# Redundant score matmuls added to the tensor engine's lead-in phases of the self and cross attention

A Trainium2 kernel in raw Bass, reviewed for correctness before it was run.

## The reference

~~~python
import numpy as np
import jax
import jax.numpy as jnp
def _softmax(x, axis=-1):
    return jax.nn.softmax(x, axis=axis)
def _gelu(x):
    return jax.nn.gelu(x, approximate=True)
def _silu(x):
    return jax.nn.silu(x)
def _sigmoid(x):
    return jax.nn.sigmoid(x)
def _layernorm(x, axis=-1, eps=1e-05):
    m = jnp.mean(x, axis=axis, keepdims=True)
    v = jnp.var(x, axis=axis, keepdims=True)
    return (x - m) / jnp.sqrt(v + eps)
def _scatter_add(tgt, idx, src, axis=0):
    return tgt.at[idx].add(src)
def _segment_sum(src, seg, n):
    return jax.ops.segment_sum(src, seg, n)
kernel_name = 'mk_xattn_seq_d2_seqx_r4_44d6f7'
def setup_inputs(seed: int=0):
    np.random.seed(seed)
    _w = jnp.asarray
    def _rec_inputs():
        import jax
        import jax.numpy as jnp
        _rk = jax.random.key(seed)
        x = -0.0001548 + 1 * jax.random.normal(jax.random.fold_in(_rk, 1), (2, 512, 320), jnp.float32)
        _lenS = 512 - jax.random.randint(jax.random.fold_in(_rk, 7), (2,), 0, max(1, 512 // 4) + 1, jnp.int32)
        _lenS2 = 1024 - jax.random.randint(jax.random.fold_in(_rk, 8), (2,), 0, max(1, 1024 // 4) + 1, jnp.int32)
        _ctx_768P = jax.random.normal(jax.random.fold_in(_rk, 11), (2, 16, 192), jnp.float32)
        _ctx_768c = jax.random.dirichlet(jax.random.fold_in(_rk, 511), 0.3 * jnp.ones((16,), jnp.float32), (2, 1024))
        _ctx_768t = jnp.einsum('bsk,bkd->bsd', _ctx_768c, _ctx_768P)
        _ctx_768t = _ctx_768t * jax.lax.rsqrt(jnp.mean(jnp.square(_ctx_768t)) + 1e-12) * 0.953939
        ctx_768 = 0.00141353 + 0.998943 * (_ctx_768t + 0.3 * jax.random.normal(jax.random.fold_in(_rk, 611), (2, 1024, 192), jnp.float32))
        return (x, ctx_768)
    x, ctx_768 = _rec_inputs()
    def _L0_xattn_setup():
        import jax, jax.numpy as jnp
        import numpy as np
        HEADS = 8
        NUM_TOKENS = 4
        CROSS_ATTENTION_DIM = 192
        def _mha(q, k, v, heads=HEADS):
            B, Sq, H = q.shape
            Sk = k.shape[1]
            d = H // heads
            qh = q.reshape(B, Sq, heads, d).transpose(0, 2, 1, 3)
            kh = k.reshape(B, Sk, heads, d).transpose(0, 2, 1, 3)
            vh = v.reshape(B, Sk, heads, d).transpose(0, 2, 1, 3)
            scores = jnp.einsum('bhqd,bhkd->bhqk', qh, kh) * jnp.asarray(d, q.dtype) ** (-0.5)
            probs = jax.nn.softmax(scores, axis=-1)
            out = jnp.einsum('bhqk,bhkd->bhqd', probs, vh)
            return out.transpose(0, 2, 1, 3).reshape(B, Sq, H)
        key = jax.random.key(seed)
        ks = jax.random.split(key, 10)
        B, S, H, CAD, T = (4, 256, 320, CROSS_ATTENTION_DIM, NUM_TOKENS)
        sc = 0.02
        return {'hidden_states': jax.random.normal(ks[0], (B, S, H), jnp.float32), 'encoder_hidden_states': jax.random.normal(ks[1], (B, 77 + T, CAD), jnp.float32), 'Wq': jax.random.normal(ks[2], (H, H), jnp.float32) * sc, 'Wk': jax.random.normal(ks[3], (CAD, H), jnp.float32) * sc, 'Wv': jax.random.normal(ks[4], (CAD, H), jnp.float32) * sc, 'Wq_ca': jax.random.normal(ks[5], (T, H), jnp.float32) * sc, 'Wk_ca': jax.random.normal(ks[6], (CAD, H), jnp.float32) * sc, 'Wv_ca': jax.random.normal(ks[7], (CAD, H), jnp.float32) * sc, 'Wout': jax.random.normal(ks[8], (H, H), jnp.float32) * sc, 'b_out': jnp.zeros((H,), jnp.float32)}
    _L0_xattn_all = _L0_xattn_setup()
    _L0_xattn_in = {k: v for k, v in _L0_xattn_all.items() if k in ('Wq', 'Wk', 'Wv', 'Wq_ca', 'Wk_ca', 'Wv_ca', 'Wout', 'b_out')}
    del _L0_xattn_all
    def _L1_xattn_setup():
        import jax, jax.numpy as jnp
        import numpy as np
        D = 320
        H = 20
        DH = D // H
        CTX = 192
        FF_IN = 4 * D
        EPS = 1e-05
        def _ln(x, g, b):
            m = jnp.mean(x, axis=-1, keepdims=True)
            v = jnp.mean(jnp.square(x - m), axis=-1, keepdims=True)
            return (x - m) * jax.lax.rsqrt(v + EPS) * g + b
        def _attn(x, ctx, wq, wk, wv, wo, bo, heads):
            b, n, _ = x.shape
            j = ctx.shape[1]
            dh = wq.shape[1] // heads
            scale = dh ** (-0.5)
            q = (x @ wq).reshape(b, n, heads, dh).transpose(0, 2, 1, 3)
            k = (ctx @ wk).reshape(b, j, heads, dh).transpose(0, 2, 1, 3)
            v = (ctx @ wv).reshape(b, j, heads, dh).transpose(0, 2, 1, 3)
            sim = jnp.einsum('bhid,bhjd->bhij', q, k) * scale
            a = jax.nn.softmax(sim, axis=-1)
            out = jnp.einsum('bhij,bhjd->bhid', a, v)
            out = out.transpose(0, 2, 1, 3).reshape(b, n, heads * dh)
            return out @ wo + bo
        key = jax.random.key(seed)
        ks = jax.random.split(key, 24)
        r = lambda k, shp, s: jax.random.normal(k, shp, dtype=jnp.float32) * s
        d = {'x': r(ks[0], (8, 256, D), 1.0), 'context': r(ks[1], (8, 77, CTX), 1.0), 'heads': H, 'n1_g': jnp.ones((D,), jnp.float32), 'n1_b': jnp.zeros((D,), jnp.float32), 'q1': r(ks[2], (D, D), D ** (-0.5)), 'k1': r(ks[3], (D, D), D ** (-0.5)), 'v1': r(ks[4], (D, D), D ** (-0.5)), 'o1_w': r(ks[5], (D, D), D ** (-0.5)), 'o1_b': jnp.zeros((D,), jnp.float32), 'n2_g': jnp.ones((D,), jnp.float32), 'n2_b': jnp.zeros((D,), jnp.float32), 'q2': r(ks[6], (D, D), D ** (-0.5)), 'k2': r(ks[7], (CTX, D), CTX ** (-0.5)), 'v2': r(ks[8], (CTX, D), CTX ** (-0.5)), 'o2_w': r(ks[9], (D, D), D ** (-0.5)), 'o2_b': jnp.zeros((D,), jnp.float32), 'n3_g': jnp.ones((D,), jnp.float32), 'n3_b': jnp.zeros((D,), jnp.float32), 'ff_w1': r(ks[10], (D, 2 * FF_IN), D ** (-0.5)), 'ff_b1': jnp.zeros((2 * FF_IN,), jnp.float32), 'ff_w2': r(ks[11], (FF_IN, D), FF_IN ** (-0.5)), 'ff_b2': jnp.zeros((D,), jnp.float32)}
        return d
    _L1_xattn_all = _L1_xattn_setup()
    _L1_xattn_in = {k: v for k, v in _L1_xattn_all.items() if k in ('n1_g', 'n1_b', 'q1', 'k1', 'v1', 'o1_w', 'o1_b', 'n2_g', 'n2_b', 'q2', 'k2', 'v2', 'o2_w', 'o2_b', 'n3_g', 'n3_b', 'ff_w1', 'ff_b1', 'ff_w2', 'ff_b2')}
    del _L1_xattn_all
    return {'x': x, 'ctx_768': ctx_768, 'L0_xattn_Wq': _L0_xattn_in['Wq'], 'L0_xattn_Wk': _L0_xattn_in['Wk'], 'L0_xattn_Wv': _L0_xattn_in['Wv'], 'L0_xattn_Wq_ca': _L0_xattn_in['Wq_ca'], 'L0_xattn_Wk_ca': _L0_xattn_in['Wk_ca'], 'L0_xattn_Wv_ca': _L0_xattn_in['Wv_ca'], 'L0_xattn_Wout': _L0_xattn_in['Wout'], 'L0_xattn_b_out': _L0_xattn_in['b_out'], 'L1_xattn_n1_g': _L1_xattn_in['n1_g'], 'L1_xattn_n1_b': _L1_xattn_in['n1_b'], 'L1_xattn_q1': _L1_xattn_in['q1'], 'L1_xattn_k1': _L1_xattn_in['k1'], 'L1_xattn_v1': _L1_xattn_in['v1'], 'L1_xattn_o1_w': _L1_xattn_in['o1_w'], 'L1_xattn_o1_b': _L1_xattn_in['o1_b'], 'L1_xattn_n2_g': _L1_xattn_in['n2_g'], 'L1_xattn_n2_b': _L1_xattn_in['n2_b'], 'L1_xattn_q2': _L1_xattn_in['q2'], 'L1_xattn_k2': _L1_xattn_in['k2'], 'L1_xattn_v2': _L1_xattn_in['v2'], 'L1_xattn_o2_w': _L1_xattn_in['o2_w'], 'L1_xattn_o2_b': _L1_xattn_in['o2_b'], 'L1_xattn_n3_g': _L1_xattn_in['n3_g'], 'L1_xattn_n3_b': _L1_xattn_in['n3_b'], 'L1_xattn_ff_w1': _L1_xattn_in['ff_w1'], 'L1_xattn_ff_b1': _L1_xattn_in['ff_b1'], 'L1_xattn_ff_w2': _L1_xattn_in['ff_w2'], 'L1_xattn_ff_b2': _L1_xattn_in['ff_b2']}
def reference(x, ctx_768, L0_xattn_Wq, L0_xattn_Wk, L0_xattn_Wv, L0_xattn_Wq_ca, L0_xattn_Wk_ca, L0_xattn_Wv_ca, L0_xattn_Wout, L0_xattn_b_out, L1_xattn_n1_g, L1_xattn_n1_b, L1_xattn_q1, L1_xattn_k1, L1_xattn_v1, L1_xattn_o1_w, L1_xattn_o1_b, L1_xattn_n2_g, L1_xattn_n2_b, L1_xattn_q2, L1_xattn_k2, L1_xattn_v2, L1_xattn_o2_w, L1_xattn_o2_b, L1_xattn_n3_g, L1_xattn_n3_b, L1_xattn_ff_w1, L1_xattn_ff_b1, L1_xattn_ff_w2, L1_xattn_ff_b2):
    import jax
    import jax.numpy as jnp
    def _L0_xattn_ref(hidden_states, encoder_hidden_states, Wq, Wk, Wv, Wq_ca, Wk_ca, Wv_ca, Wout, b_out):
        import jax, jax.numpy as jnp
        import numpy as np
        HEADS = 8
        NUM_TOKENS = 4
        CROSS_ATTENTION_DIM = 192
        def _mha(q, k, v, heads=HEADS):
            B, Sq, H = q.shape
            Sk = k.shape[1]
            d = H // heads
            qh = q.reshape(B, Sq, heads, d).transpose(0, 2, 1, 3)
            kh = k.reshape(B, Sk, heads, d).transpose(0, 2, 1, 3)
            vh = v.reshape(B, Sk, heads, d).transpose(0, 2, 1, 3)
            scores = jnp.einsum('bhqd,bhkd->bhqk', qh, kh) * jnp.asarray(d, q.dtype) ** (-0.5)
            probs = jax.nn.softmax(scores, axis=-1)
            out = jnp.einsum('bhqk,bhkd->bhqd', probs, vh)
            return out.transpose(0, 2, 1, 3).reshape(B, Sq, H)
        residual = hidden_states
        unet_size = residual.shape[1]
        end_pos = encoder_hidden_states.shape[1] - NUM_TOKENS
        enc = encoder_hidden_states[:, :end_pos, :]
        ca = encoder_hidden_states[:, end_pos:, :]
        query = hidden_states @ Wq
        keyt = enc @ Wk
        valt = enc @ Wv
        hs = _mha(query, keyt, valt)
        ca_q1 = jnp.einsum('btc,th->bch', ca, Wq_ca)
        indices = np.linspace(0, CROSS_ATTENTION_DIM - 1, unet_size).astype(np.int64)
        ca_q1 = ca_q1[:, indices, :]
        ca_hs1 = _mha(ca_q1, residual, residual)
        ca_q2 = ca_hs1 @ Wq
        ca_k2 = ca @ Wk_ca
        ca_v2 = ca @ Wv_ca
        ca_hs2 = _mha(ca_q2, ca_k2, ca_v2)
        out = hs + ca_hs2
        out = out @ Wout + b_out
        out = out + residual
        return out
    def _L1_xattn_ref(x, context, heads, n1_g, n1_b, q1, k1, v1, o1_w, o1_b, n2_g, n2_b, q2, k2, v2, o2_w, o2_b, n3_g, n3_b, ff_w1, ff_b1, ff_w2, ff_b2):
        import jax, jax.numpy as jnp
        import numpy as np
        D = 320
        H = 20
        DH = D // H
        CTX = 192
        FF_IN = 4 * D
        EPS = 1e-05
        def _ln(x, g, b):
            m = jnp.mean(x, axis=-1, keepdims=True)
            v = jnp.mean(jnp.square(x - m), axis=-1, keepdims=True)
            return (x - m) * jax.lax.rsqrt(v + EPS) * g + b
        def _attn(x, ctx, wq, wk, wv, wo, bo, heads):
            b, n, _ = x.shape
            j = ctx.shape[1]
            dh = wq.shape[1] // heads
            scale = dh ** (-0.5)
            q = (x @ wq).reshape(b, n, heads, dh).transpose(0, 2, 1, 3)
            k = (ctx @ wk).reshape(b, j, heads, dh).transpose(0, 2, 1, 3)
            v = (ctx @ wv).reshape(b, j, heads, dh).transpose(0, 2, 1, 3)
            sim = jnp.einsum('bhid,bhjd->bhij', q, k) * scale
            a = jax.nn.softmax(sim, axis=-1)
            out = jnp.einsum('bhij,bhjd->bhid', a, v)
            out = out.transpose(0, 2, 1, 3).reshape(b, n, heads * dh)
            return out @ wo + bo
        h1 = _ln(x, n1_g, n1_b)
        x = _attn(h1, h1, q1, k1, v1, o1_w, o1_b, heads) + x
        h2 = _ln(x, n2_g, n2_b)
        x = _attn(h2, context, q2, k2, v2, o2_w, o2_b, heads) + x
        h3 = _ln(x, n3_g, n3_b)
        proj = h3 @ ff_w1 + ff_b1
        a, g = jnp.split(proj, 2, axis=-1)
        ff = a * jax.nn.gelu(g, approximate=False) @ ff_w2 + ff_b2
        return ff + x
    x = _L0_xattn_ref(x, ctx_768, L0_xattn_Wq, L0_xattn_Wk, L0_xattn_Wv, L0_xattn_Wq_ca, L0_xattn_Wk_ca, L0_xattn_Wv_ca, L0_xattn_Wout, L0_xattn_b_out)
    x = _L1_xattn_ref(x, ctx_768, 20, L1_xattn_n1_g, L1_xattn_n1_b, L1_xattn_q1, L1_xattn_k1, L1_xattn_v1, L1_xattn_o1_w, L1_xattn_o1_b, L1_xattn_n2_g, L1_xattn_n2_b, L1_xattn_q2, L1_xattn_k2, L1_xattn_v2, L1_xattn_o2_w, L1_xattn_o2_b, L1_xattn_n3_g, L1_xattn_n3_b, L1_xattn_ff_w1, L1_xattn_ff_b1, L1_xattn_ff_w2, L1_xattn_ff_b2)
    return x
_drawn_inputs = setup_inputs
def setup_inputs(seed=0):
    import zlib
    import numpy as np
    out = dict(_drawn_inputs(seed))
    spreads = {'L0_xattn_b_out': (0.0, 0.1),
     'L1_xattn_n1_g': (1.0, 0.2),
     'L1_xattn_n1_b': (0.0, 0.1),
     'L1_xattn_o1_b': (0.0, 0.1),
     'L1_xattn_n2_g': (1.0, 0.2),
     'L1_xattn_n2_b': (0.0, 0.387),
     'L1_xattn_o2_b': (0.0, 0.1),
     'L1_xattn_n3_g': (1.0, 0.2),
     'L1_xattn_n3_b': (0.0, 0.1),
     'L1_xattn_ff_b1': (0.0, 0.1),
     'L1_xattn_ff_b2': (0.0, 0.1)}
    factors = {'L0_xattn_Wq': 8.0, 'L0_xattn_Wk': 8.0, 'L0_xattn_Wq_ca': 43.706, 'L0_xattn_Wk_ca': 26.742}
    for name, (base, spread) in spreads.items():
        noise = np.random.default_rng([zlib.crc32(name.encode()), seed]).standard_normal(out[name].shape)
        drawn = base * np.exp(spread * noise) if base else spread * noise
        out[name] = jnp.asarray(drawn.astype(out[name].dtype))
    for name, factor in factors.items():
        out[name] = (out[name] * factor).astype(out[name].dtype)
    return out
~~~

## The kernel before

This version passed the check below.

Parts that the change does not touch are left out, as marked.

~~~python
import numpy as np
import concourse.bass as bass
from concourse import mybir
F32 = mybir.dt.float32
F32R = mybir.dt.float32r
ALU = mybir.AluOpType
ACT = mybir.ActivationFunctionType
AX = mybir.AxisListType
B, SQ, D = 2, 512, 320
SK, DC = 1024, 192
TOK = B * SQ
TT = TOK // 128
FTILES = [(0, 128), (128, 128), (256, 64)]
KF = len(FTILES)
CT, CP = 2, 96
NCA = 4
UQ = DC
H0, D0 = 8, 40
H1, D1 = 20, 16
FF = 4 * D
FT = FF // 128
EPS = 1e-5
RING = 4
PRING = 4
SLOTS = 4
SBANKS = (4, 5, 6)
W0, W1 = D0 + 2, D1 + 1
V0, V1 = H0 * W0 + 64 - W0, H1 * W1 + 32 - W1
OBANK = 7
class Attention:
    def __init__(self, name, heads, d, width, stack, nq, qt, keys, lead):
        self.name, self.heads, self.d = name, heads, d
        self.width = width
        self.g = 128 // width
        self.pairs = self.g // 2
        self.groups = B * heads // self.g
        self.tiles = B * -(-heads // (self.g * stack))
        self.stack, self.inner = stack, self.g // stack
        self.rows = 3 * d
        self.nq, self.qt, self.nqt = nq, qt, nq // qt
        self.keys = keys
        self.row = SK if keys > SQ else SQ
        self.kt = -(-keys // 128)
        self.size = [min(128, keys - 128 * t) for t in range(self.kt)]
        self.chunks = [(c, min(512, keys - c)) for c in range(0, keys, 512)]
        self.items = [(stack * i + e, q, c) for i in range(self.inner) for q in range(self.nqt)
                      for c in range(len(self.chunks)) for e in range(stack)]
        self.per_step = len(self.items) // self.kt
        self.lead = lead
        self.cols = self.g * self.nqt
        self.scale = float(d) ** -0.5
        assert len(self.items) % self.kt == 0
    def tile(self, n):
        per = self.groups // B
        return n // per * (self.tiles // B) + n % per // self.stack
    def ends_tile(self, n):
        per = self.groups // B
        return n % per % self.stack == self.stack - 1 or n % per == per - 1
    def base(self, j):
        return 64 * (j % self.stack)
    def column(self, j, q):
        return (j % self.stack * self.inner + j // self.stack) * self.nqt + q
A_MAIN = Attention("main", H0, D0, 64, 1, SQ, 128, SK - NCA, 13)
A_CA = Attention("ca", H0, D0, 64, 1, UQ, 96, SQ, 10)
A_SELF = Attention("self", H1, D1, 32, 2, SQ, 128, SQ, 8)
A_CROSS = Attention("cross", H1, D1, 32, 2, SQ, 128, SK, 12)
class Group:
    def __init__(self, a, n, number):
        self.a, self.n, self.number = a, n, number
        self.turn = number % SLOTS
class Stream:
    def __init__(self, name, attentions, number):
        self.name = name
        self.groups = []
        for a in attentions:
            for n in range(a.groups):
                self.groups.append(Group(a, n, number + len(self.groups)))
        self.steps = [(i, t) for i, g in enumerate(self.groups) for t in range(g.a.kt)]
        self.first_step, self.first_pair, pairs, k = {}, {}, 0, 0
        self.item_use, self.flip_use, self.item_at, self.freed_by, items = {}, {}, {}, [], 0
        for s, (i, t) in enumerate(self.steps):
            a = self.groups[i].a
            if t == 0:
                self.first_step[i], self.first_pair[i] = s, pairs
            pairs += a.pairs
            for m in range(t * a.per_step, (t + 1) * a.per_step):
                self.item_use[i, m], k = k, k + 1
                self.item_at[i, m], items = items, items + 1
                self.freed_by.append(("item", items))
            if t == 0 and i > 0:
                self.flip_use[i - 1], k = k, k + 1
                self.freed_by.append(("flip", i))
        self.flip_use[len(self.groups) - 1] = k
        self.negated_to, negated = [], 0
        for g in self.groups:
            negated += len(g.a.chunks) > 1
            self.negated_to.append(negated)
        self.all_pairs = pairs
        self.lead = self.groups[0].a.lead
    def pairs_to(self, i):
        return self.first_pair[i] + self.groups[i].a.kt * self.groups[i].a.pairs
    def chunks_at(self, s):
        reach = [s0 + self.groups[i].a.lead for s0, (i, t) in enumerate(self.steps[:s + 1])]
        before = max([self.lead - 1] + reach[:-1])
        return range(before + 1, max(before, reach[-1]) + 1)
# ... lines 106 to 112 left out
S_FIRST = Stream("first", (A_MAIN, A_CA), 0)
S_SELF = Stream("self", (A_SELF,), 16)
S_CROSS = Stream("cross", (A_CROSS,), 26)
def build(nc, ins, out_dram):
# ... lines 117 to 224 left out
    PS = nc.alloc_psum_tensor("PS", [128, 8, 512], F32)
    def dram(name, shape):
        return nc.dram_tensor(name, shape, F32, kind="Internal").ap()
# ... lines 228 to 232 left out
    def sem(name):
        count[0] += 1
        return nc.alloc_semaphore(name)
# ... lines 236 to 281 left out
    KP = [128, 64]
# ... lines 283 to 351 left out
    class Prepared:
# ... lines 353 to 368 left out
        def pool(self, pool, *names):
            for n in names:
# ... lines 371 to 374 left out
                pool.wait_ge(self.low, self.order.index(n) + 1)
    first_in = Prepared("first", {
        "x0a": x_parts(0)[0], "x0b": x_parts(0)[1], "wq": weight_parts(w_s0, *WQ), "c0a": ctx_parts(0)[0], "c0b": ctx_parts(0)[1],
        "wk0": weight_parts(w_k0, *WK0), "wv0": weight_parts(w_v0, *WV0),
        "c1a": ctx_parts(1)[0], "c1b": ctx_parts(1)[1], "x1a": x_parts(1)[0], "x1b": x_parts(1)[1],
        "wk2": weight_parts(w_k2, *WK2), "wv2": weight_parts(w_v2, *WV2)})
    TOKENS = token_parts(x_high2, x_mixed2)
# ... lines 382 to 401 left out
    class Projection:
# ... lines 403 to 436 left out
        def wait_slot(self, eng, i):
# ... lines 438 to 440 left out
            elif self.follows:
                eng.wait_ge(self.follows.stored[s], 16 * sum(self.follows.slot(k) == s for k in range(self.follows.ns)))
    first = Projection("first", first_jobs())
    second = Projection("second", second_jobs(), (0, 1, 2), (3, OBANK), first)
    selfp = Projection("selfp", self_jobs(), (2, 3, OBANK))
    selfv = Projection("selfv", self_value_jobs(), (), (0, 1))
    crossp = Projection("crossp", cross_jobs(), (2, 3, 6, 7))
    class Side:
        def __init__(self, jobs, span, ahead=0):
            self.jobs, self.span, self.ahead = jobs, span, ahead
            self.phases = []
            for ph, _ in jobs:
                if ph not in self.phases:
                    self.phases.append(ph)
        def share(self, x):
            n = len(self.jobs)
            start = min(x + self.ahead, self.span) if x else 0
# ... lines 458 to 469 left out
    def inputs_in(eng, ph, j):
        if ph is first and j["at"] == 0:
            first_in.wait(eng, "x0a", "x0b", "wq")
        if ph is first and j["at"] == Q0_END:
            first_in.wait(eng, "c0a", "c0b", "wk0")
        if ph is first and j["at"] == K0_END:
            first_in.wait(eng, "wv0")
        if "needs" in j:
# ... lines 478 to 490 left out
    def pe_projection(pe, ph, jobs=None):
        nb = len(ph.banks)
        for j in ph.jobs if jobs is None else jobs:
# ... lines 494 to 508 left out
            else:
                for k, (w, a) in enumerate(j["mm"]):
                    mm = nc.tensor.matmul(o, w, a, start=(k == 0), stop=(k == len(j["mm"]) - 1))
            mm.then_inc(ph.product, 1)
    def heads_of(v, heads, w):
# ... lines 514 to 588 left out
    for st in (S_FIRST, S_SELF, S_CROSS):
        for g in st.groups:
# ... lines 591 to 605 left out
            g.loads = brought[g.place]
    def q_view(g):
        a = g.a
        return g.q_t[:, 0:a.inner * a.nq].rearrange("p (i n) -> p i n", i=a.inner)
    def k_view(g):
        a = g.a
        return g.k_t[:, 0:a.inner * a.row].rearrange("p (i n) -> p i n", i=a.inner)
# ... lines 613 to 630 left out
    def sp_load_m(sp, st, i):
# ... lines 632 to 635 left out
        for e in range(a.stack):
            f, r = a.base(e) + a.rows, 2 * cols * e
            sp.dma_start(g.q_t[f:f + 2, 0:cols * a.qt].bitcast(F32).rearrange("s (c n) -> s c n", n=a.qt),
                         msplit[r:r + 2 * cols, g.turn, 0:a.qt].bitcast(F32)).then_inc(g.m_sem, 16)
    def sp_load(sp, st, i):
        sp_load_k(sp, st.groups[i])
# ... lines 642 to 649 left out
    def sp_first(sp):
        st = S_FIRST
        sp_projection(sp, first, first.jobs[:Q0_END + 4])
        sp.wait_ge(first_ones, 1)
        first.wait_some_stored(sp, Q0_END + 2)
        sp_load(sp, st, 0)
        sp_projection(sp, first, first.jobs[Q0_END + 4:])
        for x in range(A_MAIN.kt + 1):
            sp_projection(sp, second, [j for _, j in first_side.share(x)])
            if x == 0:
                first.wait_stored(sp)
            if x in (0, 4):
                sp_load(sp, st, 1 + x // 4)
        for x in range(A_MAIN.kt + 1, st.lead):
            sp_projection(sp, second, [j for _, j in first_side.share(x)])
        second.wait_stored(sp)
        sp.wait_ge(second.product, len(second.jobs))
# ... lines 667 to 685 left out
            if i + SLOTS < nm:
                sp_load(sp, st, i + SLOTS)
            else:
                c = nm + 2 * (i + SLOTS - nm)
                sp_load(sp, st, c)
                sp_load(sp, st, c + 1)
        for i in range(nm + 2, len(st.groups)):
            sp_load_m(sp, st, i)
    def sp_self(sp):
        st = S_SELF
        sp_projection(sp, selfp, selfp.jobs[:4])
        sp.wait_ge(stack_ones, 1)
        selfp.wait_some_stored(sp, 2)
        sp_load(sp, st, 0)
        sp_projection(sp, selfp, selfp.jobs[4:2 * KF])
        sp_load(sp, st, 1)
        sp_projection(sp, selfp, selfp.jobs[2 * KF:2 * KF + 4])
        selfp.wait_some_stored(sp, 4)
        sp_load(sp, st, 2)
        sp_projection(sp, selfp, selfp.jobs[2 * KF + 4:])
        sp_load_m(sp, st, 0)
        selfp.wait_stored(sp)
        sp.dma_start(w_s0[:], ins["q2"]).then_inc(loaded_q2, 16)
        sp.wait_ge(selfv.product, len(selfv.jobs))
        sp.wait_ge(stack_ones, 2)
        sp_load(sp, st, SLOTS - 1)
        for i in range(len(st.groups) - 1):
            sp_load_m(sp, st, i + 1)
            if i + SLOTS < len(st.groups):
                sp.wait_ge(st.pair, st.pairs_to(i))
                sp_load(sp, st, i + SLOTS)
    def sp_cross(sp):
        st, before = S_CROSS, S_SELF
        for i in range(SLOTS):
            sp.wait_ge(before.pair, before.pairs_to(len(before.groups) - SLOTS + i))
            sp_load_k(sp, st.groups[i])
        sp_projection(sp, crossp, crossp.jobs[:1])
        crossp.wait_some_stored(sp, 1)
        sp_load_q(sp, st.groups[0])
        sp_projection(sp, crossp, crossp.jobs[1:KF])
        sp_load_q(sp, st.groups[1])
        sp_projection(sp, crossp, crossp.jobs[KF:])
        crossp.wait_some_stored(sp, KF)
        for i in range(2, SLOTS):
            sp_load_q(sp, st.groups[i])
        crossp.wait_stored(sp)
        sp_load_m(sp, st, 0)
        for i in range(len(st.groups) - 1):
            sp_load_m(sp, st, i + 1)
            if i + SLOTS < len(st.groups):
                sp.wait_ge(st.pair, st.pairs_to(i))
                sp_load(sp, st, i + SLOTS)
    def wide_bank(c):
        return 4 * (c % 2)
    def flip_bank(st, i):
        at_chunk = st.first_step[i + 1] if i + 1 < len(st.groups) else len(st.steps)
        if st is S_CROSS and at_chunk < st.lead:
            return wide_bank(at_chunk + 1) + 3
        return SBANKS[st.flip_use[i] % 3]
    def pe_attention(pe, st, side=None):
        wide = st is S_CROSS
        def wide_items(c):
            per = st.groups[0].a.per_step
            if c >= 2:
                pe.wait_ge(st.score_free, per * (c - 1))
            for n, (i, m) in enumerate(st.chunk(c)[1]):
                g = st.groups[i]
                a = g.a
                j, q, part = a.items[m]
                if m == 0:
                    pe.wait_ge(q_loaded[g.place], g.loads)
                if n == 3 and c and st.chunk(c - 1)[0] is not None:
                    pe.wait_ge(st.flipped, st.chunk(c - 1)[0] + 1)
                c0, cn = a.chunks[part]
                f = a.base(j)
                nc.tensor.matmul(PS[0:a.qt, wide_bank(c) + n, 0:cn],
                                 q_view(g)[f:f + a.rows, j // a.stack, q * a.qt:(q + 1) * a.qt],
                                 k_view(g)[f:f + a.rows, j // a.stack, c0:c0 + cn],
                                 start=True, stop=True).then_inc(st.score, 1)
            if st.chunk(c)[0] is not None:
                pe.wait_ge(st.score_free, per * c)
                flip(st.chunk(c)[0], waits=False)
        def bank_free(k):
            if k >= 3:
                by, n = st.freed_by[k - 3]
                pe.wait_ge(st.score_free if by == "item" else st.flipped, n)
        def item(i, m):
            g = st.groups[i]
            a = g.a
            j, q, c = a.items[m]
            k = st.item_use[i, m]
            if m == 0:
                pe.wait_ge(q_loaded[g.place], g.loads)
            bank_free(k)
            c0, cn = a.chunks[c]
            f = a.base(j)
            nc.tensor.matmul(PS[0:a.qt, SBANKS[k % 3], 0:cn],
                             q_view(g)[f:f + a.rows, j // a.stack, q * a.qt:(q + 1) * a.qt],
                             k_view(g)[f:f + a.rows, j // a.stack, c0:c0 + cn],
                             start=True, stop=True).then_inc(st.score, 1)
        def flip(i, waits=True):
            g = st.groups[i]
            a = g.a
            pe.wait_ge(st.m_low, i + 1)
            if waits:
                bank_free(st.flip_use[i])
            nc.tensor.transpose(PS[0:2 * a.cols, flip_bank(st, i), 0:a.qt],
                                mparts[0:a.qt, g.turn, 0:2 * a.cols].bitcast(F32),
                                ident[0:a.qt, 0:a.qt]).then_inc(st.flip, 1)
        def maxima(chunks, first=0, last=None):
            for c in chunks:
                for i, m in st.chunk(c)[1][first:last]:
                    item(i, m)
        def flips(chunks):
            for c in chunks:
                if st.chunk(c)[0] is not None:
                    flip(st.chunk(c)[0])
        def scores(i, t, p):
            g = st.groups[i]
            a = g.a
            sz = a.size[t]
            if t == 0 and p == 0:
                pe.wait_ge(g.m_sem, g.m_loads)
            x = st.first_pair[i] + t * a.pairs + p
            pe.wait_ge(st.exp, x + 1)
            for half in range(2):
                j = 2 * p + half
                f = a.base(j)
                mm = nc.tensor.matmul(PS[0:sz, 2 * (x % 2) + half, 0:a.nq],
                                      k_view(g)[f:f + a.rows + 2, j // a.stack, t * 128:t * 128 + sz],
                                      q_view(g)[f:f + a.rows + 2, j // a.stack, :], start=True, stop=True)
            mm.then_inc(st.pair, 1)
        def values(i, t, p):
            g = st.groups[i]
            a = g.a
            sz, w = a.size[t], a.width
            if t == 0 and p == 0:
                pe.wait_ge(st.out_read, i + 1)
                if a is A_CA and g.n == 0:
                    pe.wait_ge(x_filled, TT)
            x = st.first_pair[i] + t * a.pairs + p
            pe.wait_ge(st.exp, x + 3)
            per = a.groups // B
            tile = g.n // per * (a.row // 128) + t
            for half in range(2):
                j = 2 * p + half
                h = g.n % per * a.g + j
                mm = nc.tensor.matmul(PS[w * j:w * j + w, OBANK, 0:a.nq],
                                      a.vc[0:sz, tile, a.vw * h:a.vw * h + w],
                                      probs[0:sz, x % PRING, half, 0:a.nq],
                                      start=(t == 0), stop=(t == a.kt - 1), tile_position=(0, w * j))
            mm.then_inc(st.used, 1)
        for x in range(st.lead):
            if wide:
                wide_items(x)
            elif side is self_side:
                among = 2 if x else 0
                for n, (ph, j) in enumerate(side.share(x)):
                    pe_projection(pe, ph, [j])
                    maxima([x], among * n, among * (n + 1))
                maxima([x], among * len(side.share(x)))
                flips([x])
            else:
                for ph, j in side.share(x):
                    pe_projection(pe, ph, [j])
                maxima([x])
                flips([x])
        if wide:
            pe.wait_ge(st.score_free, st.groups[0].a.per_step * (st.lead - 1 + st.lead % 2))
        for ph in side.phases if side is not None else []:
            if ph.ns:
                pe.wait_ge(ph.low, ph.ns)
            if ph.nv:
                pe.wait_ge(ph.padded, ph.nv)
        one = st.groups[0].a.pairs == 1
        for s in range(2 if one else 1):
            for p in range(st.groups[0].a.pairs):
                scores(*st.steps[s], p)
        if one:
            for s in range(0, len(st.steps), 2):
                for u in (s, s + 1):
                    if u + 2 < len(st.steps):
                        scores(*st.steps[u + 2], 0)
                    maxima(st.chunks_at(u))
                values(*st.steps[s], 0)
                values(*st.steps[s + 1], 0)
                if s >= len(st.steps) - 8:
                    pe_ca_keys(pe, (s - len(st.steps) + 8) // 2)
                for u in (s, s + 1):
                    flips(st.chunks_at(u))
        else:
            for s in range(len(st.steps)):
                if s + 1 < len(st.steps):
                    scores(*st.steps[s + 1], 0)
                maxima(st.chunks_at(s), 0, 2)
                if s + 1 < len(st.steps):
                    scores(*st.steps[s + 1], 1)
                maxima(st.chunks_at(s), 2, 3)
                for p in range(2):
                    values(*st.steps[s], p)
                maxima(st.chunks_at(s), 3)
                flips(st.chunks_at(s))
    def act_attention(act, st, side=None):
        def flipped(chunks):
            for c in chunks:
                i = st.chunk(c)[0]
                if i is not None:
                    g = st.groups[i]
                    a = g.a
                    act.wait_ge(st.flip, i + 1)
                    nc.scalar.copy(msplit[0:2 * a.cols, g.turn, 0:a.qt],
                                   PS[0:2 * a.cols, flip_bank(st, i), 0:a.qt]).then_inc(st.flipped, 1)
        for c in range(st.lead):
            if side is not None:
                for ph, j in side.share(c):
                    act_projection(act, ph, [j])
            flipped([c])
        for ph in side.phases if side is not None else []:
            ph.wait_stored(act)
        one = st.groups[0].a.pairs == 1
        x = 0
        for s, (i, t) in enumerate(st.steps):
            a = st.groups[i].a
            for p in range(a.pairs):
                act.wait_ge(st.used, x + 1)
                act.wait_ge(st.pair, x + 1)
                nc.scalar.activation(probs[0:a.size[t], x % PRING, :, 0:a.nq],
                                     PS[0:a.size[t], 2 * (x % 2):2 * (x % 2) + 2, 0:a.nq],
                                     ACT.Exp, scale=a.scale).then_inc(st.exp, 1)
                x += 1
            if one and s % 2 and s >= 3:
                flipped(st.chunks_at(s - 3))
                flipped(st.chunks_at(s - 2))
            if not one and s >= 1:
                flipped(st.chunks_at(s - 1))
    def dve_attention(dve, st, side=None):
        def part_maxima(i):
            g = st.groups[i]
            a = g.a
            nch = len(a.chunks)
            if nch == 1 and st is not S_FIRST:
                return
            dve.wait_ge(st.score_free, st.item_at[i, len(a.items) - 1] + 1)
            m = negm[0:a.qt, g.turn, 0:a.cols].rearrange("p (e c) -> p e c", e=a.stack)
            parts = mparts[0:a.qt, g.turn, 0:2 * a.cols].rearrange("p (e s c) -> p e s c", e=a.stack, s=2)
            if nch > 1:
                nc.vector.tensor_reduce(negm[0:a.qt, g.turn, 0:a.cols],
                                        maxp[0:a.qt, g.turn, 0:a.cols * nch].rearrange("p (c k) -> p c k", k=nch),
                                        AX.X, ALU.max, negate=True).then_inc(st.negated, 1)
                if st is not S_FIRST:
                    return
# ... lines 937 to 941 left out
        def reduce(i, m):
# ... lines 943 to 946 left out
            dve.wait_ge(st.score, st.item_at[i, m] + 1)
            nch = len(a.chunks)
            o = a.column(j, q) * nch + c
            nc.vector.tensor_reduce((maxp if nch > 1 else negm)[0:a.qt, g.turn, o:o + 1],
                                    PS[0:a.qt, SBANKS[k % 3], 0:a.chunks[c][1]],
                                    AX.X, ALU.max, negate=nch == 1).then_inc(st.score_free, 1)
        def wide_maxima(c):
# ... lines 954 to 960 left out
            dve.wait_ge(st.score, st.item_at[i, m] + a.per_step)
            to = maxp[0:a.qt, g.turn, :].rearrange("p (e r c) -> p r c e", e=a.stack, c=2)[:, t, :, :]
            nc.vector.tensor_reduce(to, PS[0:a.qt, wide_bank(c):wide_bank(c) + 4, :].rearrange(
                "p (c e) n -> p c e n", e=a.stack), AX.X, ALU.max).then_inc(st.score_free, a.per_step)
        def maxima(chunks, normalising=None):
            if normalising is not None and normalising[1] == 0:
                normalise(*normalising)
                normalising = None
            for c in chunks:
                ended, items = st.chunk(c)
                if ended is not None:
# ... lines 972 to 979 left out
        def normalise(i, part):
# ... lines 981 to 1000 left out
            elif part == 3 and a.ends_tile(g.n):
                dve.wait_ge(st.scaled, i + 1)
                nc.vector.transpose(a.dest[:, a.tile(g.n), 0:a.nq], turned[:, 0:a.nq] if a.stack == 1 else packed[:, :]
                                    ).then_inc(a.out_done, 1)
        for x in range(st.lead):
            if st is S_CROSS:
                wide_maxima(x)
            elif side is self_side:
                ended, items = st.chunk(x)
                if ended is not None:
                    part_maxima(ended)
                among = 2 if x else 0
                for n, (ph, j) in enumerate(side.share(x)):
                    for i, m in items[among * n:among * (n + 1)]:
                        reduce(i, m)
                    dve_projection(dve, ph, [j])
                for i, m in items[among * len(side.share(x)):]:
                    reduce(i, m)
            else:
                for ph, j in side.share(x):
                    dve_projection(dve, ph, [j])
                maxima([x])
        for s, (i, t) in enumerate(st.steps):
            maxima(st.chunks_at(s), normalising=(i - 1, t) if t < 4 and i > 0 else None)
        for part in range(4):
            normalise(len(st.groups) - 1, part)
    def pool_maxima(pool, st, i):
        g = st.groups[i]
        a = g.a
        if len(a.chunks) > 1:
            pool.wait_ge(st.negated, st.negated_to[i])
        else:
            pool.wait_ge(st.score_free, st.item_at[i, len(a.items) - 1] + 1)
        m = negm[0:a.qt, g.turn, 0:a.cols].rearrange("p (e c) -> p e c", e=a.stack)
        parts = mparts[0:a.qt, g.turn, 0:2 * a.cols].rearrange("p (e s c) -> p e s c", e=a.stack, s=2)
        nc.gpsimd.tensor_copy(parts[:, :, 0, :], m).then_inc(st.m_high, 1)
        pool.wait_ge(st.m_high, i + 1)
        nc.gpsimd.tensor_tensor(parts[:, :, 1, :], m, parts[:, :, 0, :].bitcast(F32),
                                ALU.subtract).then_inc(st.m_low, 1)
    def pool_scale(pool, st, i):
# ... lines 1041 to 1044 left out
        if a.tile(g.n) > 0:
            pool.wait_ge(a.out_done, a.tile(g.n))
        f = D1 * (g.n % (a.groups // B) % 2)
        nc.gpsimd.tensor_tensor(packed[:, :].rearrange("p (b r) -> p b r", r=32)[:, :, f:f + D1],
                                turned[:, 0:a.nq].rearrange("p (b r) -> p b r", r=32)[:, :, 1:1 + D1],
                                recip[:, 0:n].rearrange("p (b o) -> p b o", o=1).to_broadcast([128, n, D1]),
                                ALU.mult).then_inc(st.scaled, 1)
    def pool_groups(pool, st, first):
        for i in range(len(st.groups)):
            pool_scale(pool, st, i)
            if i + first < len(st.groups):
                pool_maxima(pool, st, i + first)
    x_blank, x_filled = sem("x_blank"), sem("x_filled")
    def pool_blank(v, heads, w, ones):
# ... lines 1059 to 1096 left out
    def pe_ca_product(pe, w, bank):
        for m, (f0, fn) in enumerate(FTILES):
            for k in range(CT):
                mm = nc.tensor.matmul(PS[0:fn, bank, 8 * m:8 * m + 8], w[0:KP[k], k, f0:f0 + fn],
                                      ctx_last[0:KP[k], k, :], start=(k == 0), stop=(k == CT - 1))
        return mm
    def pe_ca_output(pe, b, out):
        pe.wait_ge(ca_evac, 2)
        for m, (f0, fn) in enumerate(FTILES):
            mm = nc.tensor.matmul(out[0:32, :], vbd[0:fn, b, m, :, :].rearrange("p h t -> p (h t)"),
                                  w_s1[0:fn, m, :], start=(m == 0), stop=(m == KF - 1))
        return mm
# ... lines 1109 to 1116 left out
    def pe_ca_keys(pe, g):
# ... lines 1118 to 1121 left out
        for m, (f0, fn) in enumerate(FTILES):
            mm = nc.tensor.matmul(PS[:, SBANKS[0], 64 * g:64 * g + 64], w_qt[0:fn, m, 128 * g:128 * g + 128],
                                  kbd[0:fn, :, m, :, :].rearrange("p b h t -> p b (h t)"),
                                  start=(m == 0), stop=(m == KF - 1))
        if g == 3:
            mm.then_inc(ca_prod, 1)
    def pe_ca_scores(pe):
        pe.wait_ge(A_CA.out_done, A_CA.groups)
        pe.wait_ge(ca_ready, 1)
        for b in range(B):
            for h in range(2):
                for g in range(4):
                    mm = nc.tensor.matmul(PS[0:CP, 3, 64 * b + 32 * h:64 * b + 32 * h + 32],
                                          ca_t[:, b * 4 + g, 96 * h:96 * h + 96], kw[:, g, b, :],
                                          start=(g == 0), stop=(g == 3))
        mm.then_inc(ca_prod, 1)
    def pe_ca_expand(pe):
        pe.wait_ge(ca_evac, 4)
        for b in range(B):
            for h in range(2):
                mm = nc.tensor.matmul(PS[0:32, 6 + b, 0:SQ], p3[:, b, h, :], onehot[:, h, :],
                                      start=(h == 0), stop=(h == 1))
            mm.then_inc(ca_prod, 1)
    def act_ca_keys(act):
        act.wait_ge(ca_prod, 1)
        nc.scalar.copy(kw[:, :, :, :].rearrange("p g b c -> p (g b c)"), PS[:, SBANKS[0], 0:256]).then_inc(ca_ready, 1)
    def act_ca_tail(act):
        act.wait_ge(ca_evac, 3)
# ... lines 1150 to 1170 left out
    class Join:
# ... lines 1172 to 1183 left out
        ready = sem("join_ready")
    join0 = Join(4, w_pad_a, 0, 0, True)
    join1 = Join(3, w_out1, 1, 1, False)
    join2 = Join(3, w_out2, 2, 2, False)
# ... lines 1188 to 1194 left out
    def pe_join(pe, jn, a, then=None, between=None):
        def outputs(t):
# ... lines 1197 to 1201 left out
            for g in range(jn.groups):
                mm = nc.tensor.matmul(PS[:, t % 2, 0:D], out_t[:, b * jn.groups + g, c:c + 128], jn.w[:, g, :],
                                      start=(g == 0), stop=(g == jn.groups - 1 and not jn.ca))
            return mm
        def product(t):
            b, c = t // 4, (t % 4) * 128
            mm = None if jn.ca and t < 2 else outputs(t)
            if jn.ca:
                if t % 4 == 0:
                    pe.wait_ge(ca_ready, 3 + b)
                mm = nc.tensor.matmul(PS[:, t % 2, 0:D], ep3[:, b, c:c + 128], vw[:, b, :], start=False, stop=True)
            mm.then_inc(jn.product, 1)
        def flip(t):
# ... lines 1215 to 1217 left out
            for m, (f0, fn) in enumerate(jn.ftiles):
                mm = nc.tensor.transpose(PS[0:fn, 4 + t % 2, 128 * m:128 * m + 128], xhat[:, t % 2, f0:f0 + fn],
                                         ident[:, :])
            mm.then_inc(jn.flipped, 1)
# ... lines 1222 to 1307 left out
    BEFORE = [("w1", 0), ("w1", 1)]
    FF_SPLITS = BEFORE + [p for i in range(B * FT) for p in after_inner(i) + [("inner", i)]]
    BY_POOL = BEFORE[:1]
# ... lines 1311 to 1337 left out
    UP_TERMS = [(w, k, a) for k in range(2)
                for w, a in ((w1_high, act_high), (w1_high, act_low), (w1_low, act_high))]
    UP_TERMS += [(w1_high, 2, act_high), (w1_low, 2, act_high)]
    def pe_up(pe, i, part):
# ... lines 1342 to 1353 left out
        for n, (w, k, a) in enumerate(UP_TERMS):
            mm = nc.tensor.matmul(PS[:, up_bank(i, part), :], w[:, k, f0:f0 + 128], a[:, k, cols],
                                  start=(n == 0), stop=(n == len(UP_TERMS) - 1))
        if part == 1:
            mm.then_inc(ff_product, 1)
    def pe_ff(pe):
# ... lines 1360 to 1362 left out
        def down(t, parts):
            if t >= 4 and parts[0] == 0:
                pe.wait_ge(ff_out, t - 3)
            rows = slice((t % 4) * 128, (t % 4 + 1) * 128)
            for m in parts:
                if t % 4 == 0:
                    wait_low(pe, "inner", FT * (t // 4) + m)
                for n, (a, w) in enumerate(((ff_high, w2_high), (ff_high, w2_low), (ff_low, w2_high))):
                    mm = nc.tensor.matmul(PS[:, 4 + t % 4, 0:D], a[:, m, rows], w[:, m, :],
                                          start=(m == 0 and n == 0), stop=(m == FT - 1 and n == 2))
            if parts[-1] == FT - 1:
# ... lines 1374 to 1419 left out
    with block:
        @block.sync
        def _(sp):
# ... lines 1423 to 1447 left out
            sp.wait_ge(out_stored, 16 * TT)
        @block.tensor
        def _(pe):
            for st in (S_FIRST, S_SELF, S_CROSS):
                pe.sem_inc(st.used, PRING)
            pe_projection(pe, first)
            pe.wait_ge(first.low, first.ns)
            pe.wait_ge(first.padded, first.nv)
            pe_attention(pe, S_FIRST, side=first_side)
            pe.wait_ge(S_FIRST.out_read, 1 + len(S_FIRST.groups))
            pe.wait_ge(loaded_b, ALL_B)
            pe.wait_ge(loaded_p, ALL_P)
            pe_join(pe, join0, A_MAIN, selfp)
            pe.wait_ge(join0.added, join0.end)
            pe_attention(pe, S_SELF, side=self_side)
            pe.wait_ge(loaded_o1, 16)
            pe_join(pe, join1, A_SELF, crossp)
# ... lines 1465 to 1470 left out
        def _(act):
# ... lines 1472 to 1478 left out
            first_in.act(act, "c0a", "c0b", "wk0", "wv0")
            act_projection(act, first, first.jobs[:Q0_END + 2])
            act.wait_ge(loaded_e, ALL_E)
            first_in.act(act, "c1a")
            act_projection(act, first, first.jobs[Q0_END + 2:Q0_END + 4])
            first_in.act(act, "c1b")
            act_projection(act, first, first.jobs[Q0_END + 4:K0_END])
            act.wait_ge(pads_set, 1)
            act_projection(act, first, first.jobs[K0_END:])
            act_attention(act, S_FIRST, side=first_side)
            act_ca_keys(act)
            act.wait_ge(loaded_b, ALL_B)
# ... lines 1491 to 1494 left out
            act.wait_ge(v1_set, 1)
            act_attention(act, S_SELF, side=self_side)
            act.wait_ge(loaded_q2, 16)
            cross_in.act(act, "wq2")
# ... lines 1499 to 1503 left out
        def _(dve):
# ... lines 1505 to 1511 left out
            first_in.dve(dve, "c0a", "c0b", "wk0", "wv0")
            dve_projection(dve, first, first.jobs[:Q0_END + 3])
            dve.wait_ge(loaded_e, ALL_E)
            first_in.dve(dve, "c1a")
            dve_projection(dve, first, first.jobs[Q0_END + 3:Q0_END + 5])
            first_in.dve(dve, "c1b")
            dve_projection(dve, first, first.jobs[Q0_END + 5:K0_END])
            dve_attention(dve, S_FIRST, side=first_side)
            self_in.dve(dve, "wq1", "wk1", "wv1")
            dve_ca_tail(dve)
            dve_join(dve, join0, selfp)
            dve_attention(dve, S_SELF, side=self_side)
            dve_join(dve, join1, crossp)
            dve_attention(dve, S_CROSS)
# ... lines 1526 to 1573 left out
def kernel(**inputs):
# ... lines 1575 to 1612 left out
    f32 = x.dtype
    one = _np.zeros((UQ, SQ), f32)
    one[_np.linspace(0, DC - 1, SQ).astype(_np.int64), _np.arange(SQ)] = 1.0
    mask = _np.zeros((D, H0, NCA), f32)
    for h in range(H0):
# ... lines 1618 to 1621 left out
    feed = {
# ... lines 1623 to 1634 left out
        "brows": _np.concatenate([i[L0 + "b_out"], i[L1 + "o1_b"], i[L1 + "o2_b"], i[L1 + "ff_b2"]]),
        "onehot": tiles(one, CP), "hmask": tiles(mask.reshape(D, H0 * NCA)), "ident": _np.eye(128, dtype=f32),
    }
    nc = _bacc.Bacc("TRN2", target_bir_lowering=False, num_devices=1)
    arrays, args = {}, {}
    for name, a in feed.items():
        a = _np.ascontiguousarray(a)
        arrays[f"in_{name}"] = a
        args[name] = nc.dram_tensor(f"in_{name}", a.shape, _mybir.dt.from_np(a.dtype), kind="ExternalInput").ap()
    out = nc.dram_tensor("out_0", (TOK, D), _mybir.dt.float32, kind="ExternalOutput").ap()
# ... lines 1645 to 1648 left out
~~~

## The change

The tensor engine waits on other engines while the first row maxima are computed, so its clock may drop before the dense part of the attention begins. The change fills those gaps with repeats of score matmuls whose operands are already in SBUF. Each repeat writes a PSUM region that a real matmul on the same engine overwrites before anything reads it. Repeats go into the wide chunks of the cross attention and the self chunks that carry no projection, and eight full-width ones go just before the first scores of both attentions.

~~~diff
--- before.py
+++ after.py
@@ -26,8 +26,9 @@
 SBANKS = (4, 5, 6)
 W0, W1 = D0 + 2, D1 + 1
 V0, V1 = H0 * W0 + 64 - W0, H1 * W1 + 32 - W1
 OBANK = 7
+REPEATS = 4
 class Attention:
     def __init__(self, name, heads, d, width, stack, nq, qt, keys, lead):
         self.name, self.heads, self.d = name, heads, d
         self.width = width
@@ -757,8 +758,13 @@
                 if n == 3 and c and st.chunk(c - 1)[0] is not None:
                     pe.wait_ge(st.flipped, st.chunk(c - 1)[0] + 1)
                 c0, cn = a.chunks[part]
                 f = a.base(j)
+                for _ in range(REPEATS if n == 0 else 0):
+                    nc.tensor.matmul(PS[0:a.qt, wide_bank(c) + n, 0:cn],
+                                     q_view(g)[f:f + a.rows, j // a.stack, q * a.qt:(q + 1) * a.qt],
+                                     k_view(g)[f:f + a.rows, j // a.stack, c0:c0 + cn],
+                                     start=True, stop=True)
                 nc.tensor.matmul(PS[0:a.qt, wide_bank(c) + n, 0:cn],
                                  q_view(g)[f:f + a.rows, j // a.stack, q * a.qt:(q + 1) * a.qt],
                                  k_view(g)[f:f + a.rows, j // a.stack, c0:c0 + cn],
                                  start=True, stop=True).then_inc(st.score, 1)
@@ -768,9 +774,9 @@
         def bank_free(k):
             if k >= 3:
                 by, n = st.freed_by[k - 3]
                 pe.wait_ge(st.score_free if by == "item" else st.flipped, n)
-        def item(i, m):
+        def item(i, m, repeats=0):
             g = st.groups[i]
             a = g.a
             j, q, c = a.items[m]
             k = st.item_use[i, m]
@@ -778,8 +784,12 @@
                 pe.wait_ge(q_loaded[g.place], g.loads)
             bank_free(k)
             c0, cn = a.chunks[c]
             f = a.base(j)
+            for _ in range(repeats):
+                nc.tensor.matmul(PS[0:a.qt, SBANKS[k % 3], 0:cn],
+                                 q_view(g)[f:f + a.rows, j // a.stack, q * a.qt:(q + 1) * a.qt],
+                                 k_view(g)[f:f + a.rows, j // a.stack, c0:c0 + cn], start=True, stop=True)
             nc.tensor.matmul(PS[0:a.qt, SBANKS[k % 3], 0:cn],
                              q_view(g)[f:f + a.rows, j // a.stack, q * a.qt:(q + 1) * a.qt],
                              k_view(g)[f:f + a.rows, j // a.stack, c0:c0 + cn],
                              start=True, stop=True).then_inc(st.score, 1)
@@ -791,12 +801,12 @@
                 bank_free(st.flip_use[i])
             nc.tensor.transpose(PS[0:2 * a.cols, flip_bank(st, i), 0:a.qt],
                                 mparts[0:a.qt, g.turn, 0:2 * a.cols].bitcast(F32),
                                 ident[0:a.qt, 0:a.qt]).then_inc(st.flip, 1)
-        def maxima(chunks, first=0, last=None):
+        def maxima(chunks, first=0, last=None, repeats=0):
             for c in chunks:
                 for i, m in st.chunk(c)[1][first:last]:
-                    item(i, m)
+                    item(i, m, repeats)
         def flips(chunks):
             for c in chunks:
                 if st.chunk(c)[0] is not None:
                     flip(st.chunk(c)[0])
@@ -842,9 +852,9 @@
                 among = 2 if x else 0
                 for n, (ph, j) in enumerate(side.share(x)):
                     pe_projection(pe, ph, [j])
                     maxima([x], among * n, among * (n + 1))
-                maxima([x], among * len(side.share(x)))
+                maxima([x], among * len(side.share(x)), repeats=0 if side.share(x) else 2)
                 flips([x])
             else:
                 for ph, j in side.share(x):
                     pe_projection(pe, ph, [j])
@@ -857,8 +867,12 @@
                 pe.wait_ge(ph.low, ph.ns)
             if ph.nv:
                 pe.wait_ge(ph.padded, ph.nv)
         one = st.groups[0].a.pairs == 1
+        for _ in range(0 if one else REPEATS * 2):
+            g = st.groups[0]
+            nc.tensor.matmul(PS[:, 3, 0:SQ], q_view(g)[0:g.a.rows, 0, 0:128], k_view(g)[0:g.a.rows, 0, 0:SQ],
+                             start=True, stop=True)
         for s in range(2 if one else 1):
             for p in range(st.groups[0].a.pairs):
                 scores(*st.steps[s], p)
         if one:
~~~

## The check

The check is the build for the chip, then a run in the instruction-level simulator with its race detector on. The run must end, and the outputs must be finite and agree with the reference within bounds. The ways it can end:

A. it passes
B. a data race: two accesses to the same memory (SBUF, PSUM or DRAM) that nothing orders, a PSUM bank conflict among them
C. a semaphore race: a wait that different increments can meet, or an increment or clear that is not ordered with a wait and can change what the wait sees
D. deadlock or hang: instructions wait on each other for ever, whether the build finds the cycle, the simulator stops, or the run times out
E. NaN or inf turns up in an output or on the way
F. wrong values: finite, but they differ from the reference by more than the check allows
G. a read of memory that was never written or still holds another tile's data, or an access out of bounds
H. the build refuses the kernel: no space, an operand or instruction that the hardware rules do not allow, or a check of the builder such as low-precision accumulation
I. the chip stops the program with an error

## The review, before the run

The change adds only tensor-engine matmuls. None has a `then_inc`, and no wait is added or moved. Semaphore counts and possible cycles are therefore those of the version that passed. What remains is PSUM ownership, operand readiness and ordering.

**Repeats in `wide_items`.** They sit after `pe.wait_ge(st.score_free, per * (c - 1))` and the `q_loaded` wait. They write `wide_bank(c) + 0`, with the same operands and output as the matmul that follows. For chunks 0 and 1 the real matmul already took banks 0 and 4 with the same waits. DVE reads only after `st.score`, whose increment is on the last matmul, and PE matmuls complete in order. Safe.

**Repeats in `item`.** They follow `bank_free(k)` and write `SBANKS[k % 3]`, the bank just freed. They run only where `side.share(x)` is empty. `start=True` overwrites, so the value is unchanged. Safe.

**Eight matmuls into `PS[:, 3, 0:SQ]`.** This place deserves the least trust. It precedes the `st.exp` and `g.m_sem` waits in `scores`, so bank 3 must be free by other edges. `one` is true for `S_FIRST`, so only self and cross are concerned.

*Cross.* The lead is 12 and `per_step` is 4, so the wait before it is `score_free >= 4 * 11 = 44`. Chunk 10, the last on banks 0 to 3, has then been reduced. Chunk 11 may still be read, but it lies in banks 4 to 7. The flip of group 0 comes at chunk 8 and uses `wide_bank(9) + 3`, bank 7. Safe.

*Self.* Bank 3 last belonged to `selfp` with banks (2, 3, OBANK). If `selfp` has twelve jobs taken round robin, job 10 lands there. `q_loaded` for groups 0 and 1 does not cover that job, and `m_sem` would, but it is waited on later.
- DVE reaches `dve_attention(S_SELF)` only after `dve_join(dve, join0, selfp)`. PE waits on DVE's `score_free` from k = 3 on.
- ACT should finish the `selfp` evacuations of bank 3 before it copies flip 0. The jobs of `self_side` are in lines left out.
- Flip 0 has use number 20, so the item with k = 23, in chunk 5 of a lead of 8, waits for `st.flipped >= 1` from ACT.
- Both readers are therefore behind PE before the warm-up. `selfv` uses banks 0 and 1. Items and flips use 4 to 6.

**After the warm-up.** The next access to bank 3 is the second half of `scores` at x = 1, a PE write with `start=True` over all 128 partitions and 512 columns. ACT reads it only after `st.pair >= 2`. No stale sum can survive.

**Operands.** `q_view(g)[0:48, 0, 0:128]` and `k_view(g)[0:48, 0, 0:512]` have the shapes of an ordinary item, and group 0 has already passed its `q_loaded` wait. `sp_load_m` may be writing `q_t` at the same time, but only partitions 48:50 and 112:114. The warm-up reads 0:48, so there is no overlap. Reload of the slot waits for `st.pair >= pairs_to(0)`, later than these reads in PE order.

**Build and Python.** The output is one bank of 512 fp32, and the dtypes are those of neighbouring matmuls. `g` becomes a local of `pe_attention`, but every nested function that uses `g` assigns its own. `item` is called only through `maxima`, whose other calls keep `repeats=0`.

**Numerics.** No value that is read changes, and all operands are finite loaded data.

The remaining doubt is whether lines left out give `selfp` a bank 3 reader outside the DVE and ACT program order used above.

Chances: A 93%, B 4%, C 0.5%, D 0.5%, E 0.3%, F 0.5%, G 0.5%, H 0.5%, I 0.2%.

Forecast: A

## The result

The version failed with a data race.

~~~text
PsumBankConflict: PSUM bank conflict (core 0): PE WRITE(PS) and the earlier PE WRITE(PS) both use PSUM bank 3, partitions 0-31, and nothing orders them: the earlier instruction is PE instruction #1225 and engine PE is only synchronized with PE instructions through #1208. PSUM collision: two Tensor Engine matmuls from different row tiles (stationary operands at SBUF partitions 0 and 64, tiling mode 64x128) write the same PSUM bank quadrant (partitions 0-127 and 0-127) without ordering. The PE array runs different row tiles of one tiling mode concurrently; on trn2 this is NRT error 1004 (PSUM_COLLISION) at 4 or more fp32 columns per matmul and silently wrong sums at 1-2 columns. Order the two with a semaphore wait, or put them on different banks. (neuron-cc's scheduler fences such pairs, in a pass concourse does not run; Tile serializes the accesses to each PSUM bank.)
Prior Instruction I-2503 :  PE Matmult out=[dt.float32@PS_set+1536:[[4096, 128], [1, 512]]] in=[dt.float32r@k_sl0_94_set:[[2048, 48], [1, 512]], dt.float32r@q_sl0_90_set:[[1024, 48], [1, 128]]] start_tensor_calc=True stop_tensor_calc=True tile_size=(64, 128) tile_position=(0, 0) 
Current Instruction I-2510 :  PE Matmult out=[dt.float32@PS_set+1536:[[4096, 128], [1, 512]]] in=[dt.float32r@q_sl0_90_set+66048:[[1024, 50], [1, 512]], dt.float32r@k_sl0_94_set+131584:[[2048, 50], [1, 128]]] start_tensor_calc=True stop_tensor_calc=True tile_size=(64, 128) tile_position=(64, 0)  update:S[self_pair]++1
~~~

## The repair

A later version passed the same check. Against the failing version:

~~~diff
--- before.py
+++ after.py
@@ -864,19 +864,19 @@
             pe.wait_ge(st.score_free, st.groups[0].a.per_step * (st.lead - 1 + st.lead % 2))
         for ph in side.phases if side is not None else []:
             if ph.ns:
                 pe.wait_ge(ph.low, ph.ns)
             if ph.nv:
                 pe.wait_ge(ph.padded, ph.nv)
         one = st.groups[0].a.pairs == 1
         for _ in range(0 if one else REPEATS * 2):
             g = st.groups[0]
-            nc.tensor.matmul(PS[:, 3, 0:SQ], q_view(g)[0:g.a.rows, 0, 0:128], k_view(g)[0:g.a.rows, 0, 0:SQ],
+            nc.tensor.matmul(PS[:, 2, 0:SQ], q_view(g)[0:g.a.rows, 0, 0:128], k_view(g)[0:g.a.rows, 0, 0:SQ],
                              start=True, stop=True)
         for s in range(2 if one else 1):
             for p in range(st.groups[0].a.pairs):
                 scores(*st.steps[s], p)
         if one:
             for s in range(0, len(st.steps), 2):
                 for u in (s, s + 1):
                     if u + 2 < len(st.steps):
                         scores(*st.steps[u + 2], 0)
~~~

## Why

**Fault.** The new loop writes bank 3 from row tile 0, and the first real write to bank 3 after it comes from row tile 64. Nothing orders the two.

The warm-up line is `nc.tensor.matmul(PS[:, 3, 0:SQ], q_view(g)[0:g.a.rows, 0, 0:128], ...)`. Its operands start at partition 0 and span `3 * 16 = 48` rows, which the tool shows as `tile_size=(64, 128) tile_position=(0, 0)`.

The real scores follow in `scores`, with bank `2 * (x % 2) + half`, `j = 2 * p + half` and `f = a.base(j)`. `base` returns `64 * (j % self.stack)`, and self and cross have `stack` 2. The first step gives:
- x = 0: j = 0 at row 0 in bank 0; j = 1 at row 64 in bank 1.
- x = 1: j = 2 at row 0 in bank 2; j = 3 at row 64 in bank 3.

In `scores` of these two attentions, odd banks among 0 to 3 are therefore written from partition 64, and even banks from partition 0.

**Matching the message.** The current instruction has `PS_set+1536`, which is 3 × 512, bank 3. Its `q_sl0_90_set+66048` is 64 × 1024 + 512: partition 64, second block of 512, so j = 3. Its `k_sl0_94_set+131584` is 64 × 2048 + 512: the same j with t = 0. It increments `self_pair`. This is the second half of `scores` at x = 1 in the self attention. The prior instruction has 48 rows of `q` and `k` from partition 0 and no semaphore update, so it is a warm-up matmul. If each wait and each matmul takes one number, the two waits and two matmuls at x = 0 and the one wait and two matmuls at x = 1 fill I-2504 to I-2510. I-2503 is then the last of the eight.

**Why no wait helps.** `pe.wait_ge(g.m_sem, g.m_loads)` covers loads that follow the flip of group 0, a PE instruction issued before the warm-up. `pe.wait_ge(st.exp, x + 1)` asks for 1 and then 2. The first activation itself waits for `st.pair`, so the first of these must be met by increments placed in advance. The lines that place them are left out. Had the second been met by that activation, PE would have been synchronised past #1225. The tool says only through #1208, so it too was met in advance.

The version before the change passed the same check, so the tool found no unordered earlier write from another row tile to bank 3 there.

**Repair.** The one changed line moves the warm-up from bank 3 to bank 2. The next writer of bank 2 is j = 2 at x = 1, with `base(2) = 0`: the same row tile as the warm-up. The tool's rule is about different row tiles, so it does not apply to this pair. The same loop serves the cross attention, so the line covers that too.

The repeats in `wide_items` and in `item` stay as they were and pass. Each uses the bank and the `f` of the real matmul behind it, so its row tile is the same.

**Not settled.** The check stopped in the self attention, so the cross attention with bank 3 was not reached. By the same arithmetic it would pair row 0 with row 64. Warming bank 3 from partitions 64:112 should also avoid this pair (not run).

## On a chip

This kind of hazard is real on the chip: the Trainium skill's PSUM page reports that two tensor-engine writes from different row tiles of one tiling mode into one bank and quadrant raise error 1004 at four or more fp32 columns, and these write 512. Whether these two would overlap in time is not shown, since three score matmuls stand between them and no chip run is given.

## The review in hindsight

The review put its least trust in the right line and even found the second access: "The next access to bank 3 is the second half of `scores` at x = 1, a PE write with `start=True` over all 128 partitions and 512 columns." It then asked only whether a stale sum could survive. It assumed that two writes by one engine need no ordering beyond program order, having noted earlier that "PE matmuls complete in order". It looked for DVE and ACT readers of the bank and never computed the row tile of either writer.

The code had what was needed. `base` returns `64 * (j % self.stack)`, so j = 3 reads from partition 64, while the warm-up slices `[0:g.a.rows, ...]` from partition 0. The review used the pair 48:50 and 112:114 when it checked `sp_load_m`, so the two row halves were in view. The bank number with the two start partitions, and no wait between the two writes that covers the first, pointed to B.

## What to carry to other kernels

When a matmul is added to a PSUM bank, list the tensor-engine writers of that bank before and after it that no wait on the earlier one's completion separates from it, with the start partition of their operands. Where heads are stacked at partitions 0 and 64, a filler matmul should copy both the bank and the row base of the real matmul that follows it, and the bank's earlier readers and writers still have to be checked.
